# A change to a kernel

A Trainium2 kernel in raw Bass. Each change is traced through the code before it is run; then its result is given, and at the end why.

## The inputs

The reference program's inputs, by name, type and shape:

~~~text
L0_attn_hidden_states: float32 [8, 512, 128]
L0_attn_attention_mask: float32 [4, 128]
L0_attn_rel_embeddings: float32 [64, 128]
L0_attn_Wq: float32 [128, 128]
L0_attn_bq: float32 [128]
L0_attn_Wk: float32 [128, 128]
L0_attn_bk: float32 [128]
L0_attn_Wv: float32 [128, 128]
L0_attn_bv: float32 [128]
L0_attn_Wo: float32 [128, 128]
L0_attn_bo: float32 [128]
L0_attn_ln_scale: float32 [128]
L0_attn_ln_bias: float32 [128]
L0_ffn_weight: float32 [128, 128]
L1_attn_Wz_f: float32 [128, 128]
L1_attn_bz_f: float32 [128]
L1_attn_Wh_f: float32 [128, 128]
L1_attn_bh_f: float32 [128]
L1_attn_Wz_b: float32 [128, 128]
L1_attn_bz_b: float32 [128]
L1_attn_Wh_b: float32 [128, 128]
L1_attn_bh_b: float32 [128]
L1_attn_W_out: float32 [256, 128]
L1_attn_b_out: float32 [128]
L1_ffn_w_router: float32 [128, 8]
L1_ffn_wi: float32 [8, 128, 512]
L1_ffn_wo: float32 [8, 512, 128]
L2_attn_context: float32 [2, 256, 96]
L2_attn_Wq: float32 [128, 1024]
L2_attn_Wk: float32 [96, 1024]
L2_attn_Wv: float32 [96, 1024]
L2_attn_Wout: float32 [1024, 128]
L2_attn_bout: float32 [128]
L2_ffn_W_r: float32 [128, 128]
L2_ffn_W_k: float32 [128, 128]
L2_ffn_W_v: float32 [128, 128]
L2_ffn_mu_r: float32 [128]
L2_ffn_mu_k: float32 [128]
L3_attn_qkv_w: float32 [384, 128]
L3_attn_qkv_b: float32 [384]
L3_attn_kn_g: float32 [8]
L3_attn_kn_b: float32 [8]
L3_attn_vn_g: float32 [8]
L3_attn_vn_b: float32 [8]
L3_attn_temperature: float32 [16, 1, 1]
L3_attn_attn_bias: float32 [16, 8, 8]
L3_attn_p1_w: float32 [128, 128]
L3_attn_p1_b: float32 [128]
L3_attn_p2_w: float32 [128, 128]
L3_attn_p2_b: float32 [128]
L3_ffn_norm_g: float32 [128]
L3_ffn_norm_b: float32 [128]
L3_ffn_slot_g: float32 [128]
L3_ffn_slot_b: float32 [128]
L3_ffn_scale: float32 [1]
L3_ffn_slot_embeds: float32 [16, 64, 128]
L3_ffn_Wg: float32 [16, 128, 256]
L3_ffn_bg: float32 [16, 256]
L3_ffn_Wu: float32 [16, 128, 256]
L3_ffn_bu: float32 [16, 256]
L3_ffn_Wd: float32 [16, 256, 128]
L3_ffn_bd: float32 [16, 128]
~~~

## The kernel

This version passes the check below. Parts that the changes do not touch are left out, as marked.

~~~python
import numpy as np
from contextlib import ExitStack
import concourse.bass as bass
from concourse import mybir
F32 = mybir.dt.float32
F32R = mybir.dt.float32r
BF = mybir.dt.bfloat16
ACT = mybir.ActivationFunctionType
ALU = mybir.AluOpType
AX = mybir.AxisListType
NB, NT, NH = 8, 32, 16
SEQ = 512
NBH = NB * NH
SLOTS = 6
FRAME_D = (0, 576, 256, 832)
ROW_D = 4 * 128 + 64
ROW = ROW_D + FRAME_D[3] + 192
BACK_D = ROW_D - 64
BACK = BACK_D + FRAME_D[3] + 192
QSZ = 2 * 16 * 48 * 512 + 16 * 12 * 512
# ... lines 21 to 33 left out
def constants():
# ... lines 35 to 61 left out
    pat = np.zeros((128, 3), np.float32)
    pat[54:57, 0] = 1
    pat[48:51, 1] = 1
    pat[51:54, 2] = 1
    c["pat"] = pat
    c["mask16"] = (i[:, None] % 16 == i[None, :16]).astype(np.float32)
# ... lines 68 to 72 left out
    def wait_ge(self, sem, value):
        if value > self.seen.get(sem.name, 0):
            self.seen[sem.name] = value
            self.e.wait_ge(sem, value)
# ... lines 77 to 81 left out
class Arena:
    def __init__(self, nc, ar, at):
        self.nc, self.ar, self.at, self.top, self.n = nc, ar, at, 0, 0
# ... lines 85 to 90 left out
    def take(self, *dims, rows=128):
        n = int(np.prod(dims))
        ap = self.ar[0:rows, self.top:self.top + n]
        self.top += -(-n // 8) * 8
        assert self.top <= self.ar.shape[1], self.top
        return self.view(ap, dims)
# ... lines 97 to 99 left out
    def rounded(self, name, *dims):
        n = int(np.prod(dims))
        t = self.nc.alloc_sbuf_tensor_at(name, [128, n], F32R, offset=self.at + 4 * self.top)
# ... lines 103 to 107 left out
def flat(ap):
    return ap.rearrange("p a b -> p (a b)")
def strided(ap, *dims):
    return bass.AP(ap.tensor, ap.offset, [ap.ap[0], *(list(d) for d in dims)])
def quarters(ap):
    return ap.rearrange("p (q c) -> p q c", q=4)
def mm(pe, out, lhsT, rhs, start, stop):
    return pe.e.matmul(out, lhsT, rhs, start=start, stop=stop)
# ... lines 116 to 119 left out
def act(ac, out, in_, func, bias=0.0, scale=1.0, accum=None):
    return ac.e.activation(out, in_, func, bias=bias, scale=scale, accum_out=accum)
def copy(ac, out, in_):
    return ac.e.activation(out, in_, ACT.Copy, bias=0.0, scale=1.0)
# ... lines 124 to 127 left out
def tt(en, out, in0, in1, op):
    return en.e.tensor_tensor(out, in0, in1, op)
# ... lines 130 to 134 left out
    return dv.e.tensor_reduce(out, in_, AX.X, ALU.max, negate=True)
# ... lines 136 to 142 left out
def add_least(dv, out, in0, in1, least):
    return dv.e.tensor_tensor_reduce(out, in0, in1, -1.0, 3.0e38, ALU.add, ALU.min, least)
# ... lines 145 to 160 left out
def program(nc, a, out):
    ctx = ExitStack()
    with ctx:
# ... lines 164 to 176 left out
        AR = sb("AR", [128, 40660])
        XNr = nc.alloc_sbuf_tensor_at("XNr", [128, NT, 128], F32R, offset=xn_at)
        XTr = nc.alloc_sbuf_tensor_at("XTr", [128, NT * 128], F32R, offset=xt_at)
        PS = ctx.enter_context(nc.psum_tensor("PS", [128, 8, 512], F32))
        scr = nc.dram_tensor("scr", [SLOTS, 128 * ROW], F32, kind="Internal").ap()
# ... lines 182 to 187 left out
        n_v, n_q, n_y, n_xd, n_xp, n_tr, n_xt = (sem("n_" + k) for k in ("v", "q", "y", "xd", "xp", "tr", "xt"))
# ... lines 189 to 243 left out
        def tr(pe, out, in_):
            k = in_.shape[0]
            return pe.e.transpose(out, in_, ident[0:k, 0:k])
        A0 = Arena(nc, AR, ar_at)
        PTN = 6
        ptb = A0.take(PTN, 4, 512)
        wq, wk, wv, wo, sw = (A0.take(128) for _ in range(5))
        steps, window, bvt = A0.take(2, 128), A0.take(256), A0.take(128)
        colb, pat, mask16, far, gdif = A0.take(2), A0.take(3), A0.take(16), A0.take(2), A0.take(1)
        relT, oh, bkt = ptb[:, 0, 0, 0:64], ptb[0:64, 0, 1, 0:258], ptb[0:64, 0, 2, 0:128]
        posk, PGF, PGR = ptb[0:64, 1, 0, 0:128], ptb[:, 1, 1, 0:256], ptb[:, 1, 2, 0:256]
        PGS = ptb[:, 1, 3, 0:384].bitcast(BF).rearrange("p (a s) -> p a s", a=3)
        zero = flat(ptb[:, 2, :, :])
        PGO = A0.take16(2, 16, 128)
# ... lines 258 to 270 stand in the diff
        CW_ENDS, CW_MID = (0, 1536), (768, 1216)
        in_xn = 2 * BACK
# ... lines 273 to 279 stand in the diff
        RD = A0.take(4, 4)
        MX = A0.take(8)
        T1 = A0.take(4, 128)
        XR = A0.take(512)
        CTT = flat(T1)
        nst4 = A0.take(4, 6)
        lst, lmv, ly, lv, ltmp, loff = A0.take(4, 6), A0.take(4, 2), A0.take(4), A0.take(4), A0.take(4), A0.take(4)
        minus_half = A0.take(4)
        NT0 = dict(st=flat(PB[0].rearrange("p (a b) -> p a b", b=1))[:, 0:192].rearrange("p (a b) -> p a b", b=6),
                   mv=PB[1][:, 0:64].rearrange("p (a b) -> p a b", b=2),
                   y=PB[2][:, 0:32], v=PB[2][:, 64:96], tmp=PB[2][:, 128:160])
        B_PV, B_G, B_M = 5, 6, 7
        FIRST = {"q": 2, "k": 3, "v": 7, "far": 4, "g0": 6}
        def small_bank(what, b):
            return PS[:, B_M if b else FIRST.get(what, B_M), :]
        def band_bank(n, x):
            return PS[:, 4 if n < 2 and x else B_G, :]
# ... lines 297 to 299 left out
        G_AT.update({4 * n - 16 + 2 * x: (n, x) for n in range(6, NBH) for x in range(2)})
        CORR_AT = {0: (2, 1), 1: (3, 0), 2: (3, 1), 3: (4, 0), 4: (4, 1), 5: (5, 0), 6: (5, 1), 7: (6, 0), 8: (6, 1)}
        CORR_AT.update({4 * n - 18 + 2 * x: (n, x) for n in range(7, NBH) for x in range(2)})
        WRITE_AT = {1: 2, 3: 3, 5: 4}
        WRITE_AT.update({4 * n - 13: n for n in range(5, NBH)})
        READ_AT = {3: 2}
        READ_AT.update({4 * n - 7: n for n in range(3, NBH)})
        TMP0 = (XR, flat(T1), CT[:, :, :, :, :].rearrange("p a b c d -> p (a b c d)"))
# ... lines 308 to 311 left out
        sgn, set_mm, set_dv, set_ac, sel_ok, pg_w, pg_r = (sem("set_" + k) for k in ("sgn", "mm", "dv", "ac", "sel", "pgw", "pgr"))
        s_mm, s_mx, s_ex, t_mm, to_a = (sem("l0_" + k) for k in ("s_mm", "s_mx", "s_ex", "t_mm", "to_a"))
        g_mm, g_o, p_cr, p_w = (sem("l0_" + k) for k in ("g_mm", "g_o", "p_cr", "p_w"))
# ... lines 315 to 321 left out
        wr = [sem(f"l0_wr{k}") for k in range(2)]
        rd = [sem(f"l0_rd{k}") for k in range(3)]
        STEPS0 = 4 * NBH + 28
        AHEAD = {"q": 1, "k": 3, "far": 13, "g0": 22, "v": 51}
        XF_OUT = {2: "q", 4: "k", 14: "far", 23: "g0"}
        SPLIT_AT = 5
        HEADS = (33, 47, 62)
        ENDS = [{"heads": 17, "ct": 19, "mo": 29, "sw": 31, "stats": (34, 36, 38, 40), "var": 42, "root": 42, "scale": 46,
                 "norm": (47, 48, 49, 50), "sum": 51, "last": (58, 58, 60, 60), "lastvar": 62}] * NB
        ENDS += [{"heads": 14, "ct": 16, "mo": 18, "stats": (19, 19, 19, 19), "var": 19, "root": 19, "scale": 20, "norm": (20, 20, 20, 20),
                  "sw": 19, "sum": 21, "last": (22, 22, 22, 22), "lastvar": 22}]
        def small(u):
# ... lines 334 to 337 left out
            if b + 1 < NB:
                uses += [(k, b + 1, 0) for k, at in AHEAD.items() if r == at]
# ... lines 340 to 342 left out
        order = [(k, 0, 0) for k in ("q", "k", "v", "far", "g0")]
        for u in range(STEPS0):
            order += small(u)
        number, emptied, n_ac, n_dv = {}, [], 0, 0
        for i, use in enumerate(order):
            number[use] = i
            if use[0] in ("q", "k", "far", "g0", "ct"):
                n_ac += 1
                emptied.append((m_ac, n_ac))
# ... lines 352 to 357 stand in the diff
            en.wait_ge(opu[G % 2], 32 * (G // 2 + 1))
        def l0_pe(pe):
            pe.wait_ge(ld_pos, 80)
            mm(pe, PS[0:64, 7, 0:128], relT, wk, True, True).then_inc(set_mm, 1)
            pe.wait_ge(set_dv, 1)
            mm(pe, PS[:, 6, 0:256], posk, oh[:, 0:256], True, True)
            mm(pe, PS[:, 6, 256:258], posk, oh[:, 256:258], True, True).then_inc(set_mm, 1)
            def bank(use):
                what, b, _ = use
                i = number[use]
                if i >= 5:
                    pe.wait_ge(*emptied[i - 1])
                return small_bank(what, b)
            def small_mm(use):
                what, b, g = use
                ps = bank(use)
                if what in ("q", "k"):
                    ins = mm(pe, ps, wq if what == "q" else wk, XT[:, b * SEQ:b * SEQ + SEQ], True, True)
                elif what == "far":
                    pe.wait_ge(*emptied[number["q", b, 0]])
# ... lines 378 to 388 stand in the diff
                        ins = mm(pe, ps[:, q * 128:q * 128 + 128], XT[:, i * 128:i * 128 + 128], wv, True, True)
                elif what == "heads":
                    pe.wait_ge(os_c, 4 * b + g + 1)
                    for q in range(4):
                        ins = tr(pe, ps[:, q * 128:q * 128 + 128], OS[:, q * 128:q * 128 + 128])
                elif what == "ct":
                    pe.wait_ge(*emptied[number["heads", b, 3]])
                    for q in range(4):
                        ins = tr(pe, ps[:, q * 128:q * 128 + 128], CT[:, q, :, :, :].rearrange("p g h d -> p (g h d)"))
                elif what == "mo":
                    pe.wait_ge(*emptied[number["ct", b, 0]])
                    for q in range(4):
                        i = b * 4 + q
                        band(ps[:, q * 128:q * 128 + 128], XT[:, i * 128:i * 128 + 128], ident, True)
                        ins = add(ps[:, q * 128:q * 128 + 128], CTT[:, q * 128:q * 128 + 128], wo, True)
                else:
                    pe.wait_ge(sgn, 1)
                    for q in range(4):
                        i = b * 4 + q
                        ins = mm(pe, ps[:, q * 128:q * 128 + 128], XT[:, i * 128:i * 128 + 128], sw, True, True)
                ins.then_inc(m_mm, 1)
            def g_of(n, x):
                G, hh = divmod(n, 4)
                loaded(pe, G)
                if n >= 2:
                    pe.wait_ge(g_o, 2 * n + x)
                elif n:
                    pe.wait_ge(g_o, x + 1)
                for q in range(4):
                    ins = mm(pe, band_bank(n, x)[:, q * 128:q * 128 + 128], OP[G % OPN][x][:, hh, q * 128:q * 128 + 128],
                             PGO[:, x, n % 16, :], True, True)
                ins.then_inc(g_mm, 1)
            def scores(v):
                n, ib = divmod(v, 4)
                G, hh = divmod(n, 4)
                (OQ, OL), OU = OP[G % OPN], OPU[G % 2]
                S = PS[:, v % 3, :]
# ... lines 426 to 432 stand in the diff
                if ib == 0:
                    band(S[:, 128:256], frame(n, 1, -64, 64), ident, False)
                elif ib == 3:
                    band(S[:, 256:384], frame(n, 2, 192, 320), ident, False)
                else:
                    beside = S[:, 128 * ib - 64:128 * ib]
                    band(strided(beside, (192, 2), (1, 64)), frame(n, ib - 1, 192, 320), halves_swapped, False)
                far_step = 128 * ib + 64
                add(S[:, 0:far_step], q, OL[:, hh, 0:far_step], True)
                add(S[:, far_step:512], q, OU[:, hh, far_step:512], True).then_inc(s_mm, 1)
            def frame(n, f, lo, hi):
                at = BACK_D + FRAME_D[f]
                return CD[n % 3][:, at + lo:at + hi]
# ... lines 446 to 449 left out
            def p_tr(v):
                T = PS[:, 3 + v % 2, :]
                pe.wait_ge(s_ex, v + 1)
                if v >= 2:
                    pe.wait_ge(to_a, v - 1)
                for jb in range(4):
                    ins = tr(pe, T[:, jb * 128:jb * 128 + 128], PB[v % PBN][:, jb * 128:jb * 128 + 128])
                ins.then_inc(t_mm, 1)
            def pv(G, jb):
                b, g = divmod(G, 4)
                OB = PS[:, B_PV, :]
                if jb == 0:
                    pe.wait_ge(to_a, 16 * G + 16)
                    pe.wait_ge(*emptied[number["v", b, 0]])
                    if G:
                        pe.wait_ge(os_c, G)
                for hh in range(4):
                    ins = mm(pe, OB[32 * hh:32 * hh + 9, :], VA[b % 2][:, jb, g * 4 + hh, :], ptb[:, (4 * G + hh) % PTN, jb, :],
                             jb == 0, jb == 3)
                if jb == 3:
                    ins.then_inc(pv_mm, 1)
            pe.wait_ge(ld_id, 16)
            pe.wait_ge(dv_init, XN_0)
            for j in range(4):
                ins = tr(pe, PS[:, 0, j * 128:j * 128 + 128], XN[:, j, :])
            ins.then_inc(n_tr, 1)
            pe.wait_ge(ld[0], 9 * 16)
            pe.wait_ge(set_dv, 4)
            pe.wait_ge(n_xt, 1)
# ... lines 479 to 489 stand in the diff
            for n in range(2):
                g_of(n, 0)
                g_of(n, 1)
                for k in (4 + 2 * n, 5 + 2 * n):
                    pe.wait_ge(n_xt, k - 3)
                    norm_tr(pe, 0, k, 4, k % 4)
            pe.wait_ge(n_xt, 8)
            pe.wait_ge(*emptied[number["v", 0, 0]])
            for u in range(STEPS0):
# ... lines 499 to 512 stand in the diff
            def root(c):
                sl = slice(8 * c, 8 * c + 8)
                dv.wait_ge(n_v, c + 1)
                dv.wait_ge(n_q, c + 1)
# ... lines 517 to 522 left out
            def split(k, half):
                P, x, tmp = PARTS[k], XF[:, k, :], TMP0[k]
# ... lines 525 to 530 left out
            dv.e.memset(zero, 0.0).then_inc(dv_init, 1)
# ... lines 532 to 539 left out
            dv.e.tensor_copy(far, PS[:, 6, 256:258]).then_inc(set_dv, 1)
# ... lines 541 to 550 left out
            ts(dv, colb[:, 0:1], colb[:, 0:1], SC, None, ALU.mult).then_inc(set_dv, 1)
# ... lines 552 to 554 left out
            dv.step(dv.e.memset(SELF, 0.0))
            dv.settle()
            for x in range(2):
                for y in range(2):
                    dv.step(ts(dv, SEL[:, x, :, y], mask16, far[:, y:y + 1], None, ALU.mult))
            dv.step(tt(dv, gdif, far[:, 0:1], far[:, 1:2], ALU.subtract))
            dv.settle()
            dv.step(ts(dv, SEL[:, 1], SEL[:, 1], SC, None, ALU.mult))
            dv.step(ts(dv, SELD[:, 0], mask16, gdif, None, ALU.mult))
            dv.settle()
            ts(dv, SELD[:, 1], SELD[:, 0], SC, None, ALU.mult).then_inc(sel_ok, 1)
# ... lines 566 to 577 left out
            def v_out(b):
                dv.wait_ge(m_mm, number["v", b, 0] + 1)
                dv.wait_ge(po_init, VA_0)
                if b >= 2:
                    dv.wait_ge(pv_mm, 4 * (b - 1))
                tt(dv, VA[b % 2][:, :, :, 0:8], small_bank("v", b).rearrange("p (q h d) -> p q h d", q=4, h=16),
                   bc(bvt.rearrange("p (h d) -> p h d", h=16).unsqueeze(1), [128, 4, 16, 8]), ALU.add).then_inc(m_dv, 1)
            def g_out(n, x):
                dv.wait_ge(g_mm, 2 * n + x + 1)
# ... lines 587 to 600 stand in the diff
                ends = CW_ENDS[n % 2]
                at = (ends, CW_MID[0] - 64, CW_MID[1] - 192, ends + 192)[ib]
                dv.wait_ge(s_mm, v + 1)
# ... lines 604 to 610 stand in the diff
                dv.settle()
                dv.step(dv.e.reciprocal(RD, ps[:, :, :, 8]))
                dv.settle()
                if b and g == 0:
                    dv.wait_ge(m_mm, number["ct", b - 1, 0] + 1)
                tt(dv, CT[:, :, g, :, :], ps[:, :, :, 0:8], bc(RD.unsqueeze(3), [128, 4, 4, 8]), ALU.mult).then_inc(m_dv, 1)
            def mo_out(b):
                dv.wait_ge(m_mm, number["mo", b, 0] + 1)
                dv.wait_ge(ld_end, 4 * 16)
                tt(dv, T1, quarters(PS[:, B_M, :]), bc(bot.unsqueeze(1), [128, 4, 128]), ALU.add).then_inc(m_dv, 1)
            def tail(b, r):
                at, xs = ENDS[b + 1], slice(b * 4, b * 4 + 4)
                for q in range(4):
                    if r == at["stats"][q]:
                        dv.wait_ge(*emptied[number["mo", b, 0]])
                        dv.step(dv.e.bn_stats(lst[:, q, :], T1[:, q, :]))
                if r == at["var"]:
# ... lines 628 to 633 left out
                if r == at["scale"]:
# ... lines 635 to 639 left out
                if r == at["sw"] + 1:
                    dv.wait_ge(m_mm, number["sw", b, 0] + 1)
                    tt(dv, X[:, xs, :], quarters(PS[:, B_M, :]), X[:, xs, :], ALU.add).then_inc(m_dv, 1)
                for q in range(4):
                    if r == at["last"][q]:
                        dv.wait_ge(t1_ok, b + 1)
                        dv.step(dv.e.bn_stats(nst4[:, q, :], X[:, 4 * b + q, :]))
                if r == at["lastvar"]:
# ... lines 648 to 658 left out
            for u in range(STEPS0 + 1):
                n, ib = divmod(u, 4)
                b, r = divmod(u, 64)
                if 0 <= u - 1 < 4 * NBH:
# ... lines 663 to 665 left out
                if b >= 1:
                    at = ENDS[b]
                    if r == at["heads"] + 1:
                        heads_out(b - 1, 3)
                    if r == at["mo"] + 1:
# ... lines 671 to 676 left out
        def l0_ac(ac):
            def pattern(tile, x):
                act(ac, flat(tile), zero, ACT.Identity, bias=pat[:, x:x + 1]).then_inc(op_init, 1)
            ac.wait_ge(dv_init, PT_0)
            act(ac, NT0["tmp"][:, 24:32], zero[:, 0:8], ACT.Sqrt)
# ... lines 682 to 691 left out
            def xf_out(what, b):
                ps, k = small_bank(what, b), ("q", "k", "far", "g0").index(what)
                ac.wait_ge(m_mm, number[what, b, 0] + 1)
                ac.wait_ge(sp_p, 6 * b)
                ac.wait_ge(set_dv, 7)
                if what == "g0":
                    if b >= 2:
                        ac.wait_ge(p_cr, 2 * 16 * (b - 1))
                    steps_of = ps.rearrange("p (q x c) -> p x q c", q=4, x=2)
                    copy(ac, G0A[b % 2], steps_of[:, :, :, 32:48]).then_inc(m_ac, 1)
                elif what == "far":
                    copy(ac, XF[:, 2, :], ps).then_inc(m_ac, 1)
                else:
                    act(ac, XF[:, k, :], ps, ACT.Identity, bias=colb[:, k:k + 1], scale=1.0 if k else SC).then_inc(m_ac, 1)
            def split_ac(b, k, half):
                P, x, tmp = PARTS[k], XF[:, k, :], XR
                if half == 0:
                    ac.wait_ge(*emptied[number[("q", "k", "far")[k], b, 0]])
                    if b:
                        ac.wait_ge(qw[(b - 1) % 2], NQW * ((b - 1) // 2 + 1))
                    copy(ac, P[:, 0], x).then_inc(sp_a, 1)
                else:
                    ac.wait_ge(sp_p, 6 * b + 2 * k + 1 if b else SPLIT0[k, 0])
# ... lines 715 to 728 stand in the diff
                if G:
                    ac.wait_ge(m_mm, number["heads", (G - 1) // 4, (G - 1) % 4] + 1)
                copy(ac, OS, PS[:, B_PV, :]).then_inc(os_c, 1)
            def ct_out(b):
                ac.wait_ge(m_mm, number["ct", b, 0] + 1)
                ac.wait_ge(t1_ok, b)
                copy(ac, CTT, PS[:, B_M, :]).then_inc(m_ac, 1)
            xf_out("q", 0)
            split_ac(0, 0, 0)
            xf_out("k", 0)
            split_ac(0, 1, 0)
            norm_root(ac, 0, NT0, 1)
            split_ac(0, 0, 1)
# ... lines 742 to 749 stand in the diff
            norm_xt1(ac, 0, 3, 3)
            pattern(OP[1][1], 1)
            norm_root(ac, 0, NT0, 2)
            pattern(OPU[1], 2)
            norm_xt1(ac, 0, 4, 0)
# ... lines 755 to 759 left out
            norm_xt1(ac, 0, 7, 3)
            act(ac, sw, sw, ACT.Sign).then_inc(sgn, 1)
            for u in range(STEPS0 + 1):
                n, ib = divmod(u, 4)
# ... lines 764 to 771 stand in the diff
                    k, late = divmod(r - SPLIT_AT, 3)
                    if 0 <= k < 6 and late == 0:
                        split_ac(b + 1, k // 2, k % 2)
                G, k = divmod(u - 28, 16)
                if k == 0 and 0 <= G < 4 * NB:
                    os_out(G)
                if b >= 1:
                    if r == ENDS[b]["ct"] + 1:
                        ct_out(b - 1)
                    for q in range(4):
                        if r == ENDS[b]["norm"][q]:
                            ac.wait_ge(tn_v, 2 * b)
                            ins = act(ac, T1[:, q, :], T1[:, q, :], ACT.Identity, bias=loff[:, q:q + 1], scale=ly[:, q:q + 1])
                            if q == 3:
                                ins.then_inc(tn_n, 1)
        def l0_po(po):
            po.e.memset(PGO, 0.0).then_inc(po_init, 1)
            for k in range(2):
                po.e.memset(GG[k], 0.0).then_inc(po_init, 1)
# ... lines 791 to 793 left out
            def split(b, k, half):
                P, x, tmp = PARTS[k], XF[:, k, :], XR
# ... lines 796 to 801 left out
            def corr(n, x):
                b, h = divmod(n, 16)
                step = G0A[b % 2][:, x, :, h:h + 1]
                po.wait_ge(*emptied[number["g0", b, 0]])
                if n >= 1:
                    po.wait_ge(g_o, 2 * (n - 1) + x + 1)
                tt(po, TMP[:, x], bc(steps[:, x].unsqueeze(1), [128, 4, 128]), bc(step, [128, 4, 128]), ALU.mult).then_inc(p_cr, 1)
            def own_ends(n):
                C, at = CD[n % 3], CW_ENDS[n % 2]
                po.wait_ge(rd[n % 3], 16 * (n // 3 + 1))
                po.wait_ge(po_init, CW_0)
                if n >= 2:
                    po.wait_ge(s_mx, 4 * (n - 1))
                tt(po, strided(CW[:, at:at + 192], (512, 2), (1, 192)), strided(C[:, 0:192], (320, 2), (1, 192)),
                   strided(window[:, 64:256], (-64, 2), (1, 192)), ALU.mult).then_inc(p_w, 1)
            def own_middle(n):
                C = CD[n % 3]
                if n >= 1:
                    po.wait_ge(s_mx, 4 * n - 1)
                tt(po, strided(CW[:, CW_MID[0]:CW_MID[0] + 256], (CW_MID[1] - CW_MID[0], 2), (1, 256)),
                   strided(C[:, 64:320], (128, 2), (1, 256)), bc(window.unsqueeze(1), [128, 2, 256]), ALU.mult).then_inc(p_w, 1)
            def tail(b):
# ... lines 824 to 830 left out
                po.wait_ge(*emptied[number["sw", b, 0]])
# ... lines 832 to 834 left out
            po.e.memset(CW, 0.0).then_inc(po_init, 1)
# ... lines 836 to 842 left out
            for u in range(STEPS0 + 1):
                n, ib = divmod(u, 4)
                b, r = divmod(u, 64)
                if ib == 2 and n + 1 < NBH:
                    own_ends(n + 1)
                if ib == 0 and 1 <= n < NBH:
# ... lines 849 to 860 left out
        def l0_sp(sp):
            sp.wait_ge(set_dv, 6)
            sp.wait_ge(set_ac, 2)
            sp.e.dma_start(bass.AP(pgd.tensor, 0, [[128, 128], [128 * 128, 6], [1, 128]]),
                           flat(PGS).rearrange("p (a s) -> p a s", a=6)).then_inc(pg_w, 16)
            sp.wait_ge(pg_w, 16)
            sp.wait_ge(po_init, PGO_0)
            for k in range(2):
                for part, first, step, times in PLACES[1 - k]:
                    for x in range(first, first + step * times, step if step > 1 else times):
                        n = times if step == 1 else 1
                        src = bass.AP(pgd.tensor, (2 * part + k) * 128 * 128, [[0, n], [2048, 8], [1, 2048]])
                        sp.e.dma_start(flat(PGO[8 * x:8 * (x + n), k]), src).then_inc(pg_r, 16)
            def q_write(b, k):
# ... lines 875 to 882 left out
                if k == 2:
                    for x in range(2):
                        dst = bass.AP(qsc.tensor, base + x * 32 * 1536, [[1536, 32], [1, 1536]])
                        sp.e.dma_start(dst, flat(PARTS[2][64 * x:64 * x + 32])).then_inc(qw[b % 2], 16)
                    return
                for part, first, step, times in PLACES[k]:
                    dst = bass.AP(qsc.tensor, base + first * 8 * 8192, [[512, 128], [step * 8 * 8192, times], [1, 512]])
                    sp.e.dma_start(dst, bc(PARTS[k][:, part:part + 1, :], [128, times, 512])).then_inc(qw[b % 2], 16)
            def rows(G, k):
                return bass.AP(qsc.tensor, G // 4 % 2 * QSZ + k * 16 * 48 * 512 + G % 4 * 2048, [[8192, 48], [1, 2048]])
            def far_rows(G, k, n):
                at = G // 4 % 2 * QSZ + 2 * 16 * 48 * 512 + (32 * (k // 2) + 8 * (G % 4) + k % 2) * 1536
                return bass.AP(qsc.tensor, at, [[512, n], [3072, 4], [1, 512]])
            def load_group(G):
                o, done = OP[G % OPN], opl[G % OPN]
# ... lines 898 to 901 left out
                sp.e.dma_start(flat(o[0][0:48]), rows(G, 0)).then_inc(done, 16)
                sp.e.dma_start(o[0][48:54], far_rows(G, 0, 6)).then_inc(done, 16)
                sp.e.dma_start(flat(o[1][0:48]), rows(G, 1)).then_inc(done, 16)
                sp.e.dma_start(o[1][54:57], far_rows(G, 2, 3)).then_inc(done, 16)
            def load_upper(G):
                sp.wait_ge(qw[G // 4 % 2], NQW * (G // 8 + 1))
                sp.wait_ge(op_init, (3, 6)[min(G, 1)])
                if G >= 2:
                    sp.wait_ge(s_mm, 16 * (G - 1))
                sp.e.dma_start(flat(OPU[G % 2][0:48]), rows(G, 1)).then_inc(opu[G % 2], 16)
                sp.e.dma_start(OPU[G % 2][54:57], far_rows(G, 3, 3)).then_inc(opu[G % 2], 16)
            def write(n):
# ... lines 914 to 922 stand in the diff
                    sp.wait_ge(s_mm, 4 * (n - 2))
                    sp.wait_ge(p_w, 2 * (n - 2))
                src = bass.AP(scr.tensor, n % SLOTS * 128 * ROW + 64, [[ROW - 1, 128], [1, BACK]])
                sp.e.dma_start(CD[n % 3], src).then_inc(rd[n % 3], 16)
            for k in range(3):
# ... lines 928 to 937 left out
            for u in range(4 * NBH):
# ... lines 939 to 942 left out
                if u % 16 == 2 and u // 16 + 1 < NBH // 4:
                    load_upper(u // 16 + 1)
                if u % 16 == 6 and u // 16 + 2 < NBH // 4:
# ... lines 946 to 952 left out
        def after_l0(en):
            en.wait_ge(s_mm, 4 * NBH)
# ... lines 955 to 960 left out
            en.wait_ge(p_cr, 2 * NBH)
            en.wait_ge(p_w, 2 * NBH)
        A1 = Arena(nc, AR, ar_at)
        names1 = ["wz_f", "wh_f", "wz_b", "wh_b"]
        w1 = [A1.take(128) for _ in names1]
# ... lines 966 to 972 left out
        L, L2, E1, E2, W_ = (A1.take(NT, 8) for _ in range(5))
        m8, s8 = A1.take(NT), A1.take(NT)
        A_, (Z0, *ZG) = [A1.take(512) for _ in range(3)], [A1.take(512) for _ in range(6)]
        Z_, G_ = [Z0, *ZG[:2]], ZG[2:]
        zg_at = A1.top - 5 * 512
        H_ = [A1.take(512) for _ in range(4)]
        XIN = A1.take(8, 8, 64)
        EO1 = A1.take(4, 8, 128)
        HT = [A1.take(4, 512) for _ in range(2)]
        HT += [quarters(AR[0:128, zg_at:zg_at + 2048])]
        DD = [A1.take(8, 64) for _ in range(5)]
# ... lines 984 to 987 left out
        LESS, DIST = m8, flat(E1).rearrange("p (k c) -> p k c", k=4)
# ... lines 989 to 992 left out
        rt_mm, rt_dv, rt_ac = (sem("l1_rt_" + k) for k in ("mm", "dv", "ac"))
# ... lines 994 to 1004 left out
        def l1_pe(pe):
# ... lines 1006 to 1008 left out
            def unit(u):
# ... lines 1010 to 1013 left out
                mm(pe, PS[:, 2 * u % 4, :], w1[2 * d], xb, True, True).then_inc(u_mm, 1)
                if u >= 2:
                    pe.wait_ge(g_dv, u - 1)
                mm(pe, PS[:, (2 * u + 1) % 4, :], w1[2 * d + 1], xb, True, True).then_inc(u_mm, 1)
            def scan_out(b):
# ... lines 1019 to 1022 left out
                for q in range(4):
                    sl = slice(q * 128, q * 128 + 128)
                    mm(pe, ps[:, sl], H_[2 * b % 4][:, sl], wout[:, 0, :], True, False)
                    ins = mm(pe, ps[:, sl], H_[(2 * b + 1) % 4][:, sl], wout[:, 1, :], False, True)
                ins.then_inc(so_mm, 1)
            for i in range(NT):
                ins = mm(pe, PS[:, 6, i * 8:i * 8 + 8], XT[:, i * 128:i * 128 + 128], router, True, True)
            ins.then_inc(rt_mm, 1)
            v1, v2 = (E.rearrange("p (b q) e -> p b q e", q=4) for E in (E1, E2))
            for b in range(NB):
                unit(2 * b)
                unit(2 * b + 1)
                if b == 3:
                    pe.wait_ge(rt_dv, 2)
                    pe.wait_ge(on_po, 1)
                    for k, v in enumerate((v1, v2)):
                        ov = PS[:, 7, 256 * k:256 * k + 256].rearrange("p (b q e) -> p b q e", q=4, e=8)
                        for q in range(4):
                            prev = [(v, j) for j in range(q)] + ([(v1, j) for j in range(4)] if k else [])
                            ins = mm(pe, ov[:, :, q, :], trile, v[:, :, q, :], True, not prev)
                            for x, (pv_, j) in enumerate(prev):
                                ins = mm(pe, ov[:, :, q, :], ones128, pv_[:, :, j, :], False, x == len(prev) - 1)
# ... lines 1045 to 1050 left out
            for g in range(8):
# ... lines 1052 to 1054 left out
                for q in range(4):
# ... lines 1056 to 1059 left out
                    mm(pe, ps, XH1[:, i, :], Df, q == 0, False)
                    pe.wait_ge(xl_po, i + 1)
                    mm(pe, ps, XL1[:, i, :], Df, False, q == 3).then_inc(di_mm, 1)
            def down(p):
# ... lines 1064 to 1067 left out
                for g, f, y in [(g, f, y) for g in range(8) for f in range(4) for y in range(2)]:
                    e = 2 * p + y
                    ins = mm(pe, pv_[64 * y:64 * y + 64, g, :], HT[e % 3][:, f, g * 64:g * 64 + 64], wo2[:, e, f, :], f == 0, f == 3)
# ... lines 1071 to 1074 left out
            for e in range(8):
                for f in range(4):
                    if e:
                        pe.wait_ge(ge_ac, 4 * e + f - 3)
                    mm(pe, PS[:, f, :], wi[:, e, f * 128:f * 128 + 128], XIN[:, e, :, :].rearrange("p g c -> p (g c)"),
# ... lines 1080 to 1085 left out
            for u in range(NT + 5):
                i = u - 4
                if 0 <= i < NT and i % 2:
# ... lines 1089 to 1091 left out
                    for c in range(4):
                        for x in (i - 1, i):
                            ins = mm(pe, PS[:, 4 + x % 4, 0:128], CTB[x % 6][:, c, :], EO1[:, c, x // 4, :], c == 0, c == 3)
# ... lines 1095 to 1097 left out
                if 0 <= i < NT:
# ... lines 1099 to 1104 left out
                    for c in range(4):
                        ins = tr(pe, PS[:, i % 2, c * 128:c * 128 + 128], Df[:, c * 128:c * 128 + 128])
# ... lines 1107 to 1210 left out
        def l1_ac(ac):
# ... lines 1212 to 1217 left out
            for u in range(16):
# ... lines 1219 to 1224 left out
                act(ac, A_[u % 3], p0, ACT.Sigmoid, bias=c1x[:, 2 * d:2 * d + 1], scale=-1.0).then_inc(a_ac, 1)
                act(ac, Z_[u % 3], p0, ACT.Sigmoid, bias=c1[:, 2 * d:2 * d + 1]).then_inc(a_ac, 1)
                ac.wait_ge(u_mm, 2 * u + 2)
                act(ac, G_[u % 3], p1, ACT.Sigmoid, bias=c1[:, 2 * d + 1:2 * d + 2]).then_inc(a_ac, 1)
                if u == 1:
                    ac.wait_ge(rt_dv, 1)
                    act(ac, PROB, PROB, ACT.Exp).then_inc(rt_ac, 1)
# ... lines 1232 to 1250 left out
            ac.step(act(ac, LESS, PROB[:, :, BY_AC[0]], ACT.Copy, scale=-1.0))
            ac.settle()
            for u in range(NT + 2):
                if u < NT:
                    if u >= 5:
                        ac.wait_ge(ct_mm, u - 4)
                    for e in BY_AC:
                        dist = DIST[:, u % 2, :]
                        ac.step(act(ac, dist, iota, ACT.Abs, bias=PRI[:, u, e:e + 1], scale=-1.0))
                        ac.settle()
                        ins = act(ac, DD[u % 5][:, e, :], dist, ACT.Relu, bias=PROB[:, u, e:e + 1], scale=LESS[:, u:u + 1])
# ... lines 1262 to 1310 left out
        GU = [A2.take(1024, rows=96) for _ in range(2)]
# ... lines 1312 to 1314 left out
        PB2 = [A2.take(512) for _ in range(4)]
        XR2, XK2, KA, RG, OT2 = (A2.take(512) for _ in range(5))
# ... lines 1317 to 1320 left out
        v3, q3, y3, off3, up3, yy3 = (A2.take(4) for _ in range(6))
# ... lines 1322 to 1329 left out
        s2_mm, s2_mx, s2_ex, s2_rc, nd_dv, nd_po, t2_mm, hi2_ac, lo2_dv, pv2_mm, oc2_ac = (
            sem("l2_" + k) for k in ("s_mm", "s_mx", "s_ex", "s_rc", "nd_dv", "nd_po", "t_mm", "hi", "lo", "pv", "oc"))
# ... lines 1332 to 1366 left out
        def l2_pe(pe, l3_step):
            pe.wait_ge(ld_w2, 80)
            for k in range(4):
                w, u = ((wkT, wqT), (wvT, wout2))[k // 2]
                for x in range(4):
                    h = 4 * (k % 2) + x
                    ins = mm(pe, PS[0:96, k, x * 128:x * 128 + 128], w[:, h, :], u[:, h, :], True, True)
# ... lines 1374 to 1376 left out
            for k in range(16):
# ... lines 1378 to 1381 left out
                if k % 2 == 0:
                    ins = mm(pe, PS[:, k % 8, :], GU[0][:, h * 128:h * 128 + 128], ctxT, True, True)
# ... lines 1384 to 1400 left out
            def p_tr(v):
                T = PS[:, 3 + v % 2, :]
                pe.wait_ge(*normed(v))
                if v >= 2:
                    pe.wait_ge(lo2_dv, v - 1)
                for jb in range(4):
                    ins = tr(pe, T[:, jb * 128:jb * 128 + 128], PB2[v % 4][:, jb * 128:jb * 128 + 128])
                ins.then_inc(t2_mm, 1)
            def pv(bh, j):
                b, h = divmod(bh, 8)
                PH, PL = PT2[bh % 3]
                if j == 0:
                    pe.wait_ge(hi2_ac, 4 * bh + 4)
                    pe.wait_ge(lo2_dv, 4 * bh + 4)
                    if h == 0 and b >= 2:
                        pe.wait_ge(oc2_ac, b - 1)
                ins = m3(pe, PS[:, 5 + b % 2, :], (VW[0][:, j, h, :], VW[1][:, j, h, :]), (PH[:, j, :], PL[:, j, :]),
                         h == 0 and j == 0, h == 7 and j == 3)
                if j == 3:
                    ins.then_inc(pv2_mm, 1)
# ... lines 1421 to 1459 left out
        def l2_dv(dv, l3_step):
# ... lines 1461 to 1546 left out
            for u in range(STEPS2):
# ... lines 1548 to 1555 left out
                for b in range(NB):
# ... lines 1557 to 1566 left out
                    stat, var, _, scale, _, scale2 = norm3(b)
# ... lines 1568 to 1588 left out
        def l2_ac(ac, l3_step):
            for k in range(4):
                ac.wait_ge(gu_mm, k + 1)
                act(ac, GU[k // 2][:, (k % 2) * 512:(k % 2) * 512 + 512], PS[0:96, k, :], ACT.Copy,
                    scale=1.0 if k // 2 else C2).then_inc(gu_ac, 1)
# ... lines 1594 to 1615 left out
            def shifted(b, i):
# ... lines 1617 to 1620 left out
                act(ac, dst[:, 1:], XTb[:, b, 0:SEQ - 1], ACT.Copy, scale=mu1[:, k:k + 1]).then_inc(fx_ac, 1)
# ... lines 1622 to 1627 left out
            def exp(v):
# ... lines 1629 to 1632 left out
                act(ac, PB2[v % 4], PS[:, v % 3, :], ACT.Exp, bias=MX2[:, m:m + 1], accum=DN2[:, m:m + 1]).then_inc(s2_ex, 1)
            def tokens(b, r):
                first, _, copied, sums, second = at3(b)
# ... lines 1636 to 1656 left out
            for u in range(STEPS2):
# ... lines 1658 to 1664 left out
                for b in range(NB):
                    if u - 32 * b == 7:
                        ac.wait_ge(mi_mm, use2["r", b])
                        ac.wait_ge(fo_po, 2 * b)
                        act(ac, RG, PS[:, 7, :], ACT.Tanh, scale=0.5).then_inc(fr_ac, 1)
# ... lines 1670 to 1796 left out
        s3_mm, s3_mx, s3_ex, s3_rc, nd3_dv, nd3_ac, t3_mm, hi3_ac, lo3_dv, pv3_mm, so3_ac = (
            sem("l3_" + k) for k in ("s_mm", "s_mx", "s_ex", "s_rc", "nd_dv", "nd_ac", "t_mm", "hi", "lo", "pv", "slots"))
# ... lines 1799 to 1802 left out
        c_mj, c_ot, c_dn, c_tr, c_x = (sem("l3_c_" + k) for k in ("mj", "ot", "dn", "tr", "x"))
# ... lines 1804 to 1815 left out
        def in_order(pieces, inputs):
            at = {u: [(pieces[u - 8 * b], b) for b in range(NB) if u - 8 * b in pieces] + ([(inputs[u], 0)] if u in inputs else [])
# ... lines 1818 to 1824 left out
        def f_empty(en, use):
# ... lines 1826 to 1828 left out
            else:
                en.wait_ge(f_dv, cnt_dv[{"kv0": "kv0", "kv1": "kv1", "km": "km", "kq": "ta", "p2": "x2", "tr": "z",
# ... lines 1831 to 1839 left out
        def l3_pe(pe):
# ... lines 1841 to 1893 left out
            def p_tr(v):
                T = PS[:, T_BANK[v % 2], :]
                if v % 4 == 1:
                    pe.wait_ge(nd_po, NPO3 + v // 4 + 1)
                elif v % 4 == 3:
                    pe.wait_ge(nd3_ac, v // 4 + 1)
                else:
                    pe.wait_ge(nd3_dv, v // 2 + 1)
                if v < 2:
                    pe.wait_ge(lo2_dv, NV2)
                if v >= 2:
                    pe.wait_ge(lo3_dv, v - 1)
                for jb in range(4):
                    ins = tr(pe, T[:, jb * 128:jb * 128 + 128], PB3[v % 4][:, jb * 128:jb * 128 + 128])
                ins.then_inc(t3_mm, 1)
            def pv(g, j):
                b = g // 2
                PH, PL = PT3[g % 2]
                i = 4 * b + j
                if j == 0:
                    pe.wait_ge(hi3_ac, 4 * g + 4)
                    pe.wait_ge(lo3_dv, 4 * g + 4)
                    pe.wait_ge(f_ac, cnt_ac["xnh", b])
                    pe.wait_ge(f_po, cnt_po["polo", b])
                    if g:
                        pe.wait_ge(so3_ac, g)
                    else:
                        pe.wait_ge(*emptied2["xt", NB - 1])
                ins = m3(pe, PS[:, 7, :], (XNH[:, i, :], XNr[:, i, :]), (PH[:, j, :], PL[:, j, :]), j == 0, j == 3)
                if j == 3:
                    ins.then_inc(pv3_mm, 1)
# ... lines 1925 to 2054 left out
        def l3_ac(ac):
            def front(what, b):
# ... lines 2057 to 2079 left out
                elif what == "hi":
                    ac.wait_ge(f_pe, cnt_pe["tr", b])
# ... lines 2082 to 2107 left out
            def exp(v):
# ... lines 2109 to 2114 left out
                act(ac, PB3[v % 4], PS[:, S_BANK[v % 3], :], ACT.Exp, bias=MX3[:, m:m + 1], accum=DN3[:, m:m + 1]).then_inc(s3_ex, 1)
            def step(u):
# ... lines 2117 to 2124 left out
                if 0 <= v - 4 < NV3 and v % 4 == 3:
                    m = (v - 4) % 8
                    ac.wait_ge(s3_rc, v - 3)
                    act(ac, PB3[(v - 4) % 4], PB3[(v - 4) % 4], ACT.Copy, scale=DN3[:, m:m + 1]).then_inc(nd3_ac, 1)
# ... lines 2129 to 2132 left out
                if j == 0 and 0 <= g < 2 * NB:
                    ac.wait_ge(pv3_mm, g + 1)
                    act(ac, SLT[:, 8 * (g % 2):8 * (g % 2) + 8, g // 2, :], PS[:, 7, :].rearrange("p (e s) -> p e s", e=8),
                        ACT.Identity, bias=ncol[:, 1:2], scale=ncol[:, 0:1]).then_inc(so3_ac, 1)
            return step
        def l3_po(po):
            def front(what, b):
# ... lines 2140 to 2153 left out
                elif what == "polo":
                    po.wait_ge(f_ac, cnt_ac["xnh", b])
                    po.wait_ge(f_pe, cnt_pe["tr", b])
# ... lines 2157 to 2243 left out
        def ex_dv(dv):
# ... lines 2245 to 2249 left out
            for e in range(16):
                for f in range(2):
                    dv.wait_ge(up3_mm, 4 * e + 2 * f + 2)
                    dv.wait_ge(ge3_ac, 2 * e + f + 1)
                    G = GB[e % 3][:, f, :]
# ... lines 2255 to 2268 left out
        def ex_ac(ac):
# ... lines 2270 to 2272 left out
            for e in range(16):
                if e < 15:
                    prep_ac(ac, e + 1)
                for f in range(2):
# ... lines 2277 to 2279 left out
                    act(ac, GB[e % 3][:, f, :], PS[:, 2 * f, :], ACT.Gelu, bias=fb[:, e, 0, f:f + 1]).then_inc(ge3_ac, 1)
# ... lines 2281 to 2304 left out
        def co_pe(pe):
# ... lines 2306 to 2314 left out
            def p_tr(v):
                T = PS[:, 4 + v % 2, :]
                pe.wait_ge(s3_ex, NV3 + v + 1)
                if v >= 2:
                    pe.wait_ge(lo3_dv, NV3 + v - 1)
                else:
                    pe.wait_ge(eo3_dv, 7)
                for jb in range(4):
                    ins = tr(pe, T[:, jb * 128:jb * 128 + 128], PBC[v % 3][:, jb * 128:jb * 128 + 128])
                ins.then_inc(t3_mm, 1)
            def pv(g, j):
                PH, PL = PTC[g % 3]
                if j == 0:
                    if g == 0:
                        after_experts(pe)
                    pe.wait_ge(hi3_ac, NV3 + 4 * g + 4)
                    pe.wait_ge(lo3_dv, NV3 + 4 * g + 4)
                    if g >= 2:
                        pe.wait_ge(c_x, 2 * (g - 1))
                for y in range(2):
                    s_ = 2 * j + y
                    ins = m3(pe, PS[:, 6 + g % 2, 0:256], (EOH[s_ // 4][:, s_ % 4, g // 2, :], EOr[:, s_, g // 2, :]),
                             (PH[:, s_, :], PL[:, s_, :]), s_ == 0, s_ == 7)
                if j == 3:
                    ins.then_inc(pv3_mm, 1)
# ... lines 2340 to 2398 left out
        def co_ac(ac):
            def exp(v):
# ... lines 2401 to 2404 left out
                act(ac, PBC[v % 3], PS[:, v % 4, :], ACT.Exp, bias=MJ[:, i % 4:i % 4 + 1], accum=DNC[:, i, x:x + 1]).then_inc(s3_ex, 1)
# ... lines 2406 to 2573 left out
~~~

## The check

Each version is built for the chip and then run in the instruction-level simulator with its race detector on. The run must end, and the outputs must be finite and agree with the reference within bounds. A version can fail by a data race, a semaphore race, a deadlock, NaN or inf, wrong values, a read of memory that it has not written, or a refusal by the build. The simulator fills memory that was never written with NaN and refuses most reads of bytes that still belong to an earlier tile.

## Change 1, to the kernel above

~~~diff
--- before.py
+++ after.py
@@ -258,13 +258,12 @@
         OPN = 3
         OP = [[A0.take16(4, 512) for _ in range(2)] for _ in range(OPN)]
         OPU = [A0.take16(4, 512) for _ in range(2)]
-        SELF = A0.take(2, 64)
+        SELF = A0.take(2, 48)
         SEL, SELD = SELF[:, :, 0:32].rearrange("p x (h y) -> p x h y", y=2), SELF[:, :, 32:48]
         XF = A0.take(3, 512)
         PARTS = [A0.take16(3, 512) for _ in range(3)]
         VA = [A0.take(4, 16, 9) for _ in range(2)]
-        GG = [A0.take(ROW) for _ in range(2)]
-        GD = lambda k: strided(GG[k][:, ROW_D:ROW_D + 128], (576, 2), (256, 2), (1, 128))
+        GG = [A0.take(1024) for _ in range(2)]
         XNf = XN[:, :, :].rearrange("p a b -> p (a b)")
         CD = [A0.take(BACK), XNf[:, 0:BACK], XNf[:, BACK:2 * BACK]]
         CW = A0.take(2240)
@@ -273,7 +272,7 @@
         G0A = [A0.take(2, 4, 16), XNf[:, in_xn:in_xn + 128].rearrange("p (x q h) -> p x q h", x=2, q=4)]
         OS = XNf[:, in_xn + 128:in_xn + 640]
         lnsc, lnb, bot = (XNf[:, in_xn + 640 + 128 * k:in_xn + 768 + 128 * k] for k in range(3))
-        PBN = 3
+        PBN = 6
         PB = [A0.take(512) for _ in range(PBN)]
         TMP = A0.take(2, 4, 128)
         CT = A0.take(4, 4, 4, 8)
@@ -352,6 +351,8 @@
             else:
                 n_dv += 1
                 emptied.append((m_dv, n_dv))
+        def written(n):
+            return 96 * min(n // 2 + 1, SLOTS // 2) + 48 * max(0, n // 2 + 1 - SLOTS // 2)
         def loaded(en, G):
             en.wait_ge(opl[G % OPN], 64 * (G // OPN + 1))
         def loaded_u(en, G):
@@ -378,11 +379,16 @@
                     pe.wait_ge(*emptied[number["k", b, 0]])
                     pe.wait_ge(sel_ok, 1)
                     for x in range(2):
-                        ins = mm(pe, ps[64 * x:64 * x + 64, :], SELF[:, x], XF[:, x, :], True, True)
+                        ins = mm(pe, ps[64 * x:64 * x + 48, :], SELF[:, x], XF[:, x, :], True, True)
                 elif what == "g0":
-                    pe.wait_ge(*emptied[number["far", b, 0]])
+                    pe.wait_ge(*emptied[number["k" if b == 0 else "far", b, 0]])
                     for q in range(4):
-                        ins = tr(pe, ps[:, q * 128:q * 128 + 128], XF[:, 2, q * 128:q * 128 + 128])
+                        if b:
+                            ins = tr(pe, ps[:, q * 128:q * 128 + 128], XF[:, 2, q * 128:q * 128 + 128])
+                            continue
+                        for x in range(2):
+                            ins = mm(pe, ps[:, q * 128 + 64 * x + 32:q * 128 + 64 * x + 48], XF[:, x, q * 128:q * 128 + 128], SELD[:, x],
+                                     True, True)
                 elif what == "v":
                     for q in range(4):
                         i = b * 4 + q
@@ -426,7 +432,7 @@
                 loaded(pe, G)
                 loaded_u(pe, G)
                 if v >= 3:
-                    pe.wait_ge(s_ex, v - 2)
+                    pe.wait_ge(s_mx, v - 2)
                 pe.wait_ge(rd[n % 3], 16 * (n // 3 + 1))
                 q = OQ[:, hh, ib * 128:ib * 128 + 128]
                 band(S[:, 128 * ib:128 * ib + 128], frame(n, ib, 64, 192), ident, True)
@@ -479,11 +485,10 @@
             small_mm(("q", 0, 0))
             small_mm(("k", 0, 0))
             norm_tr(pe, 0, 1, 4, 1)
-            for what in ("v", "far"):
+            for what in ("v", "far", "g0"):
                 small_mm((what, 0, 0))
             norm_tr(pe, 0, 2, 4, 2)
             norm_tr(pe, 0, 3, 4, 3)
-            small_mm(("g0", 0, 0))
             pe.wait_ge(*emptied[number["g0", 0, 0]])
             pe.wait_ge(pg_r, 8 * 16)
             pe.wait_ge(dv_init, PV_0)
@@ -499,14 +504,15 @@
                 n, ib = divmod(u, 4)
                 if n < NBH:
                     scores(u)
-                if 0 <= u - 4 < 4 * NBH:
-                    p_tr(u - 4)
+                if 0 <= u - 5 < 4 * NBH:
+                    p_tr(u - 5)
                 if u in G_AT:
                     g_of(*G_AT[u])
                 for use in small(u):
                     small_mm(use)
                 G, r = divmod(u - 21, 16)
-                if 0 <= G < 4 * NB and r in (0, 2, 4, 6):
+                if 0 <= G < 4 * NB and r in (2, 6):
+                    pv(G, r // 2 - 1)
                     pv(G, r // 2)
         def l0_dv(dv):
             y0, v0, tmp0, mv0 = NT0["y"], NT0["v"], NT0["tmp"], NT0["mv"]
@@ -587,14 +593,8 @@
                 dv.wait_ge(p_cr, 2 * n + x + 1)
                 dv.wait_ge(po_init, GG_0)
                 if n >= 2:
-                    dv.wait_ge(wr[n % 2], 16 * (n // 2))
-                step = TMP[:, x]
-                if x == 0:
-                    ins = tt(dv, GG[n % 2][:, 0:512], band_bank(n, x), flat(step), ALU.add)
-                else:
-                    by_block = band_bank(n, x).rearrange("p (h o c) -> p o h c", h=2, o=2)
-                    ins = tt(dv, GD(n % 2), by_block, step.rearrange("p (h o) c -> p o h c", h=2), ALU.add)
-                ins.then_inc(g_o, 1)
+                    dv.wait_ge(wr[n % 2], written(n - 2))
+                tt(dv, GG[n % 2][:, 512 * x:512 * x + 512], band_bank(n, x), flat(TMP[:, x]), ALU.add).then_inc(g_o, 1)
             def least(v):
                 n, ib = divmod(v, 4)
                 S = PS[:, v % 3, :]
@@ -604,7 +604,9 @@
                 dv.wait_ge(p_w, 2 * n + (2 if ib in (1, 2) else 1))
                 if v >= 8:
                     dv.wait_ge(s_ex, v - 7)
-                add_least(dv, S, S, CW[:, at:at + 512], MX[:, v % 8:v % 8 + 1]).then_inc(s_mx, 1)
+                if v >= PBN:
+                    dv.wait_ge(t_mm, v - PBN + 1)
+                add_least(dv, PB[v % PBN], S, CW[:, at:at + 512], MX[:, v % 8:v % 8 + 1]).then_inc(s_mx, 1)
             def heads_out(b, g):
                 ps = PS[:, B_M, :].rearrange("p (q h r) -> p q h r", q=4, h=4)
                 dv.wait_ge(m_mm, number["heads", b, g] + 1)
@@ -715,14 +717,15 @@
                     copy(ac, P[:, 1], tmp if b else TMP0[k]).then_inc(sp_a, 1)
             def exp(v):
                 ac.wait_ge(s_mx, v + 1)
-                if v >= PBN:
-                    ac.wait_ge(t_mm, v - PBN + 1)
-                act(ac, PB[v % PBN], PS[:, v % 3, :], ACT.Exp, bias=MX[:, v % 8:v % 8 + 1], scale=-1.0).then_inc(s_ex, 1)
+                act(ac, PB[v % PBN], PB[v % PBN], ACT.Exp, bias=MX[:, v % 8:v % 8 + 1], scale=-1.0).then_inc(s_ex, 1)
             def p_out(v):
                 n, ib = divmod(v, 4)
                 ac.wait_ge(t_mm, v + 1)
                 if n >= PTN:
                     ac.wait_ge(pv_mm, (n - PTN) // 4 + 1)
+                elif n == 2:
+                    for k in range(2):
+                        ac.wait_ge(wr[k], written(SLOTS - 2 + k))
                 copy(ac, ptb[:, n % PTN, :, ib * 128:ib * 128 + 128], quarters(PS[:, 3 + v % 2, :])).then_inc(to_a, 1)
             def os_out(G):
                 ac.wait_ge(pv_mm, G + 1)
@@ -742,8 +745,8 @@
             split_ac(0, 1, 1)
             xf_out("far", 0)
             split_ac(0, 2, 0)
+            xf_out("g0", 0)
             split_ac(0, 2, 1)
-            xf_out("g0", 0)
             norm_xt1(ac, 0, 1, 1)
             pattern(OP[1][0], 0)
             norm_xt1(ac, 0, 2, 2)
@@ -764,8 +767,8 @@
                 b, r = divmod(u, 64)
                 if 0 <= u - 2 < 4 * NBH:
                     exp(u - 2)
-                if 0 <= u - 5 < 4 * NBH:
-                    p_out(u - 5)
+                if 0 <= u - 6 < 4 * NBH:
+                    p_out(u - 6)
                 if b + 1 < NB:
                     if r in XF_OUT:
                         xf_out(XF_OUT[r], b + 1)
@@ -914,9 +917,17 @@
                 sp.wait_ge(g_o, 2 * n + 2)
                 if n >= SLOTS:
                     sp.wait_ge(rd[(n - SLOTS) % 3], 16 * ((n - SLOTS) // 3 + 1))
-                sp.e.dma_start(bass.AP(scr.tensor, n % SLOTS * 128 * ROW, [[ROW, 128], [1, ROW]]), GG[n % 2]).then_inc(wr[n % 2], 16)
+                at, W, done = n % SLOTS * 128 * ROW, GG[n % 2], wr[n % 2]
+                if n < SLOTS:
+                    for first, step, times, width in ((512, 1024, 2, 64), (704, 576, 2, 128), (960, 0, 1, 192)):
+                        sp.e.dma_start(bass.AP(scr.tensor, at + first, [[ROW, 128], [step, times], [1, width]]),
+                                       zero[:, 0:times * width].rearrange("p (a b) -> p a b", a=times)).then_inc(done, 16)
+                sp.e.dma_start(bass.AP(scr.tensor, at, [[ROW, 128], [1, 512]]), W[:, 0:512]).then_inc(done, 16)
+                for o in range(2):
+                    frames = strided(W[:, 512 + 128 * o:640 + 128 * o], (256, 2), (1, 128))
+                    sp.e.dma_start(bass.AP(scr.tensor, at + ROW_D + 576 * o, [[ROW, 128], [256, 2], [1, 128]]), frames).then_inc(done, 16)
             def read(n):
-                sp.wait_ge(wr[n % 2], 16 * (n // 2 + 1))
+                sp.wait_ge(wr[n % 2], written(n))
                 if n % 3:
                     sp.wait_ge(n_tr, 8)
                 if n >= 3:
~~~

### Trace

1. Hunks in order.
- `SELF` shrinks from (2,64) to (2,48); `GG` from `ROW` to 1024 floats; `GD` goes.
- `PBN` 3 to 6.
- New `written(n)`: targets for `wr`.
- "far" matmul writes `ps[64x:64x+48]`; "g0" for b=0 becomes eight matmuls with `SELD` into bank 6, waiting on "k".
- `scores` waits `s_mx` instead of `s_ex`.
- PE prologue: "g0" moves ahead of `norm_tr` 2 and 3.
- `p_tr` lags 5; `pv` runs in pairs at r=2, 6.
- `g_out`: one plain add, waits `written(n-2)`.
- `least` writes `PB[v%6]`, takes the `t_mm` wait.
- `exp` runs in place on `PB`; `p_out` for n=2 waits `wr`.
- ACT prologue: `xf_out("g0",0)` moves up.
- `p_out` lags 6.
- `write`: three data DMAs, plus three zero DMAs for n<6; `read` waits `written(n)`.

2. Does `A0` fit `AR`, 40660 floats? `ROW` = 576+832+192 = 1600, `BACK` = 1536. Running totals, with `take16` counted as half (its body is left out): ptb 12288; five weights 12928; steps, window, bvt 13568; five small items 13616; PGO 15664; OP 21808; OPU 23856; SELF 23952; XF 25488; PARTS 27792; VA 28944; GG 30992; CD 32528; CW 34768; G0A 34896; PB 37968; TMP 38992; CT 39504; RD, MX 39528; T1 40040; XR 40552; nst4, lst 40600; six items of 8 give 40648. That is 162592 bytes against 162640. `assert self.top <= self.ar.shape[1]` holds by 48 bytes.

3. Who writes every byte that `xf_out("far", 0)` reads? The reader is unchanged: `copy(ac, XF[:, 2, :], ps)` with `ps = small_bank("far", 0)` = `PS[:, 4, :]`, all 128 partitions. The writer is now `mm(pe, ps[64 * x:64 * x + 48, :], SELF[:, x], ...)`: x=0 writes partitions 0–47, x=1 writes 64–111. The Trainium skill, "PSUM — Partial Sum Buffer", states that partitions of a written quadrant beyond the matmul's output keep their data untouched. Partitions 48–63 and 112–127 were covered before only by the 16 zero columns of `SELF` that this change removes.

4. Did anything write bank 4 earlier? Printed PE work before "far": the setup matmuls (banks 7 and 6), the four transposes into bank 0, "q" (bank 2), "k" (bank 3), `norm_tr(pe, 0, 1, 4, 1)`, "v" (bank 7). The last argument of `norm_tr` runs as `k % 4` and pairs with `norm_xt1(ac, 0, 1, 1)`, so it names banks 0–3. The other writers of bank 4, `band_bank(n, 1)` for n<2 and `p_tr`, come later. The body of `norm_tr` and DVE lines 532 to 539 are left out. On the printed lines, ScalarE reads 32 partitions × 512 floats of PSUM that nothing has written, on every schedule. If the read went through, NaN would land in `XF[48:64, 2]` and `XF[112:128, 2]`, and `split_ac(0, 2, 0)` would copy it on.

5. How far would that NaN travel? `q_write` stores only `PARTS[2][64 * x:64 * x + 32]`, and "g0" for b=0 no longer transposes `XF[:, 2]`. For b≥1 the bank is 7, fully written by "v", so the pad rows hold finite stale values; after the transpose they fall in columns 48–63 of each half, which `steps_of[:, :, :, 32:48]` skips. The outputs would stay clean; the fault is the read itself at b=0.

6. "g0" at b=0. q=0, x=0 writes columns 32:48; q=0, x=1 writes 96:112; q=3, x=1 writes 480:496. `steps_of` splits columns as q·128 + x·64 + c with c in 32:48: exactly those. Each matmul has start and stop set, so nothing accumulates. The product `XF[:, x, tokens]ᵀ · SELD[:, x]` equals the transposed rows 64x+32..48 of "far". `XF[:, 0:2]` and `SELD` are covered by the `emptied` and `sel_ok` waits of "far", just ahead on PE. Both operands are fp32 in SBUF. ACT still increments `m_ac` in the order q, k, far, g0, matching `emptied`.

7. Do the new DMAs tile the 1600-float row? Data: 0:512; o=0 gives 576:704 and 832:960; o=1 gives 1152:1280 and 1408:1536. Zeros: 512:576 and 1536:1600; 704:832 and 1280:1408; 960:1152. No gap, no overlap. The source block is 512+128o+256h, block q=2h+o, which is what `GD` placed at 576+576o+256h. Slots 0–5 are zeroed once and the gaps are never overwritten.

8. Counts on `wr`. Six DMAs give 96 for n<6, three give 48 after. `written(0)`=96, `written(2)`=192, `written(4)`=`written(5)`=288, `written(6)`=336, `written(127)`=288+48·61=3216. Can two writes mix on one semaphore? `write(n)` waits `g_o ≥ 2n+2`, which DVE raises only after `dv.wait_ge(wr[n % 2], written(n - 2))`. Each target is therefore the full count of a finished write.

9. `zero` aliases `ptb[:, 2]`. Its DVE memset precedes `g_out` on DVE, and `write` waits on `g_o`. The first overwrite is `p_out(8)`, n=2, ACT step 14, which waits for 288 on both `wr`. `write(5)` sits at SP step 7. The schedule of `g_of(5, ·)` is left out; n=6 is already at PE step 8, while PE first needs `to_a ≥ 9` at `p_tr(10)`, step 15. No cycle forms.

10. `PB` and the score banks. `scores(3)` reuses bank 0 and waits `s_mx ≥ 1`: `least(0)`, now the only reader, is done. `least(6)` rewrites `PB[0]` after `t_mm ≥ 1`; `p_tr(0)` itself waited `s_ex ≥ 1`. `least(v)` at DVE step v+1 needs `p_tr(v-6)` at PE step v-1. `exp(v)` waits `s_mx ≥ v+1`. `NT0` aliases `PB[0..2]`; `least(0)` waits `s_mm ≥ 1`, raised after `pe.wait_ge(n_xt, 8)`, the last norm step. `MX` keeps its `s_ex ≥ v-7` wait.

11. The shifted pipeline. `p_tr(v)` at PE step v+5 needs `exp(v)` (ACT v+2) and `p_out(v-2)` (ACT v+4). `pv(0,0)` at step 23 needs `to_a ≥ 16`: `p_out(15)` at ACT 21. `pv(G,3)` stays at 16G+27. `p_out(24)` at ACT 30 needs `pv_mm ≥ 1` from step 27; `p_out(40)` at 46 needs step 43. `p_out(511)` falls at step 517 and `pv(31,3)` at 523, inside `STEPS0` = 540. Every wait named here points to an earlier step.

12. Weighing. Space fits, the counts agree, no race or cycle appeared. One fault stands, certain on every schedule and met in the prologue: the copy out of bank 4 reads partitions 48–63 and 112–127 that the narrowed matmul no longer writes. It would be harmless only if left-out lines fill bank 4, or if the unused NaN rows go unreported; it could also be reported as NaN on the way. The forecast is a failure by a read of never-written PSUM at `xf_out("far", 0)`.

Verdict before the run: it reads memory that it has not written, or goes out of bounds (chance of passing: 30 in 100).

### Result

The version read memory that it had not written, or went out of bounds.

~~~text
RuntimeError: Attempt to read data for psum tensor PS (id: 1) accessed memory that's partially uninitialized
~~~

## Trying a fix

Step 3 found it: the partially uninitialized read of `PS` is most likely `xf_out("far", 0)` on bank 4, though the message names only the tensor. SELF at 64 columns no longer fits `AR`, so a full-height matmul must fill the bank first.

~~~diff
--- before.py
+++ after.py
@@ -379,4 +379,6 @@
                     pe.wait_ge(*emptied[number["k", b, 0]])
                     pe.wait_ge(sel_ok, 1)
+                    if b == 0:
+                        mm(pe, ps, ident, XF[:, 0, :], True, True)
                     for x in range(2):
                         ins = mm(pe, ps[64 * x:64 * x + 48, :], SELF[:, x], XF[:, x, :], True, True)
~~~

The extra matmul gives all 128 partitions of bank 4 finite values; the two narrow ones then overwrite 0–47 and 64–111. Its inputs are covered by waits already made, and no count or space changes. Later blocks use bank 7, which "v" filled. The risks are a complaint about overlapping TensorE writes without a wait, and a second fault in the shifted pipeline or the `wr` counts that the early stop hid. Chance of passing: 76 in 100.

The patched version passed the check.

The pass bears out that the unwritten pad rows of bank 4 at `b == 0` were the fault. The added matmul cures it by writing them, and `SELF` stays at 48 columns. It adds one full-bank matmul to the PE prologue. "must fill the bank first" is too strong: the copy and the splits after it could skip the pad rows instead. The patched version was not run on a chip.

## Why change 1 failed

The rule comes from the check: every byte that a ScalarE copy like this one reads must have been written, even where no later step uses the value. In the passing kernel columns 48:64 of `SELF`, zeroed by `memset(SELF, 0.0)`, made each matmul write its pad rows as well.

On a chip the copy would take stale PSUM data into pad rows that `PARTS[2][64 * x:64 * x + 32]` and `steps_of[:, :, :, 32:48]` skip, so on the printed lines only the checker objects (not run).

The trace in hindsight. Step 3 decided it, and step 4 found no earlier writer of bank 4. Step 4 rested on the left-out body of `norm_tr` and left-out DVE lines; the result, with a patch that only fills that bank before the narrowed matmuls at `b == 0`, settles that they do not fill it, and that the read itself is reported. Step 5 is right that bank 7 is "fully written by "v"": `v` of b=0 fills it in the prologue (`"v": 7`). It is not the last writer before `far` of b=1 at r=13, since "q" at r=1 and "k" at r=3 write the whole bank again; the pad rows hold finite stale values either way, and the patched version leaves them so. Step 2 rested on left-out `take16`, step 9 on the left-out start of `G_AT`, step 10 on a left-out loop line; the patched version keeps those lines. No second fault showed.

To carry over. When a matmul's output is narrowed in partitions, for instance by dropping zero columns from the stationary operand, list every reader of that PSUM bank and compare its partition range with what has been written there before that reader first runs.
